# A change to a kernel

A Trainium2 kernel in Tile. Each change is traced through the code before it is run; then its result is given, and at the end why.

## The inputs

From the reference program:

~~~python
kernel_name = 'mk_seq_preln_d2_jaxref_r8_32ae03'
~~~

The reference program's inputs, by name, type and shape:

~~~text
L0_attn_x: float32 [8, 256, 256]
L0_attn_W: float32 [256, 256]
L0_attn_g1: float32 [16]
L0_attn_g2: float32 [16]
L0_attn_g3: float32 [16]
L0_ffn_gate_w: float32 [4, 256]
L0_ffn_w1: float32 [4, 512, 256]
L0_ffn_w3: float32 [4, 512, 256]
L0_ffn_w2: float32 [4, 256, 512]
L0_ffn_sw1: float32 [256, 256]
L0_ffn_sw3: float32 [256, 256]
L0_ffn_sw2: float32 [256, 256]
L1_attn_Wk: float32 [256, 256]
L1_attn_Wv: float32 [256, 256]
L1_attn_Wr: float32 [256, 256]
L1_attn_Wo: float32 [256, 256]
L1_attn_tm_k: float32 [1, 1, 256]
L1_attn_tm_v: float32 [1, 1, 256]
L1_attn_tm_r: float32 [1, 1, 256]
L1_attn_time_decay: float32 [256]
L1_attn_time_first: float32 [256]
L1_attn_ln_g: float32 [256]
L1_attn_ln_b: float32 [256]
L1_ffn_gate_w: float32 [8, 256]
L1_ffn_gate_b: float32 [8]
L1_ffn_w1: float32 [8, 512, 256]
L1_ffn_b1: float32 [8, 512]
L1_ffn_w2: float32 [8, 256, 256]
L1_ffn_b2: float32 [8, 256]
~~~

## The kernel

This version passes the check below. Parts that the changes do not touch are left out, as marked.

~~~python
from contextlib import ExitStack
import concourse.bass as bass
import concourse.tile as tile
from concourse import mybir
from concourse.bass import ds, ts
from concourse.masks import make_identity, make_upper_triangular
from concourse._compat import with_exitstack
F32 = mybir.dt.float32
I32 = mybir.dt.int32
AF = mybir.ActivationFunctionType
ALU = mybir.AluOpType
AX = mybir.AxisListType
ENG = mybir.EngineType
P = 128
B, T, D = 8, 256, 256
NTOK = B * T
NC = D // P
TT = T // P
NH, DH = 16, 16
STRIP = 32
E1, H1, HS = 4, 512, 256
E2, I2 = 8, 256
LN_EPS = 1e-5
RMS_EPS = 1.1920928955078125e-07
ALPHA = 1.702
FLAT = 24.0
GROUPS = (tuple(range(0, 5)), tuple(range(5, 8)))
NTG = max(len(g) for g in GROUPS) * TT
TMK, TMV, TMR, DECAY, FIRST, LNG, LNB = (2 * i for i in range(7))
B1G = 14
B1L = B1G + 2 * E2
NVEC = B1L + 2 * E2
def weave(*streams):
    streams = [[g, n, 0] for g, n in streams]
    while streams:
        s = min(streams, key=lambda s: s[2] / s[1])
        s[2] += 1
        try:
            next(s[0])
        except StopIteration:
            streams.remove(s)
def one_by_one(*gens):
    for g in gens:
        yield from g
def take(gen, n):
    for _ in range(n):
        try:
            next(gen)
        except StopIteration:
            return
        yield
# ... lines 52 to 78 left out
):
    nc = tc.nc
    PSUM = bass.MemoryType.PSUM
    const = ctx.enter_context(tc.tile_pool(name="const", bufs=1))
    xpool = ctx.enter_context(tc.tile_pool(name="x", bufs=1))
    dram = ctx.enter_context(tc.tile_pool(name="dram", bufs=1, space=bass.MemoryType.DRAM))
    slots_of = [P * (2 * TT * len(g) + E2 - 1) for g in GROUPS]
    sent = [dram.tile([n, D], F32, tag=f"sent{k}", name=f"sent{k}") for k, n in enumerate(slots_of)]
    back = [dram.tile([n, D], F32, tag=f"back{k}", name=f"back{k}") for k, n in enumerate(slots_of)]
    xs = []
    for b in range(B):
        t = xpool.tile([P, TT, D], F32, tag=f"x{b}", name=f"x{b}")
        nc.sync.dma_start(out=t, in_=x[ds(b * T, T), :].rearrange("(t p) d -> p t d", p=P))
        xs.append(t)
    ident = const.tile([P, P], F32, tag="ident", name="ident")
    make_identity(nc, ident)
    def filled(name, value, shape=(P, P)):
        t = const.tile(list(shape), F32, tag=name, name=name)
        nc.gpsimd.memset(t, value)
        return t
    ones = filled("ones", 1.0)
    eps_rms = filled("eps_rms", RMS_EPS, (P, 1))
    eps_ln = filled("eps_ln", LN_EPS, (P, 1))
    minus_half = filled("minus_half", -0.5, (P, TT * NH))
    before_w = const.tile([P, P], F32, tag="before_w", name="before_w")
    make_upper_triangular(nc, before_w, val=1.0, diag=False)
    def load(pool, src, shape, pattern, eng, **kw):
        src_name = kw.pop("name")
        t = pool.tile(shape, F32, tag=src_name, name=src_name)
        eng.dma_start(out=t, in_=src.rearrange(pattern, **kw))
        return t
    awt = load(const, attn_wt, [P, NC, D], "(c p) o -> p c o", nc.scalar, p=P, name="awt")
    gv = const.tile([P, 3, DH], F32, tag="gv", name="gv")
    nc.scalar.dma_start(out=gv, in_=g123.partition_broadcast(P))
    aw = load(const, attn_w, [P, NC, D], "(c p) o -> p c o", nc.scalar, p=P, name="aw")
    vec = const.tile([P, NVEC], F32, tag="vec", name="vec")
    nc.scalar.dma_start(out=vec, in_=vecs)
    gw1 = load(const, gate1, [P, NC, E1], "(c p) e -> p c e", nc.scalar, p=P, name="gw1")
    gw2 = load(const, gate2, [P, NC, E2], "(c p) e -> p c e", nc.scalar, p=P, name="gw2")
    gb2 = const.tile([P, E2], F32, tag="gb2", name="gb2")
    nc.scalar.dma_start(out=gb2, in_=gate2_b.partition_broadcast(P))
    b2s = const.tile([E2, D], F32, tag="b2s", name="b2s")
# ... lines 121 to 123 left out
    for n in (E1, E2):
        t = const.tile([P, NTG, n], F32, tag=f"iota{n}", name=f"iota{n}")
# ... lines 126 to 128 left out
    thr = const.tile([P, E2, NTG], F32, tag="thr", name="thr")
    for k in range(NTG):
        nc.gpsimd.memset(thr[:, :, k : k + 1], float(P * k))
    place = const.tile([1, 2 * NTG + E2, E2], F32, tag="place", name="place")
    for j in range(2 * NTG + E2):
        nc.gpsimd.memset(place[:, j : j + 1, :], float(j))
    gq = const.tile([P, DH], F32, tag="gq", name="gq")
    nc.vector.tensor_scalar(gq, gv[:, 0, :], 1.0 / DH**0.5, None, ALU.mult)
    def layer_norm(pool, b, tag, bufs=None):
        st = pool.tile([P, TT, nc.vector.BN_STATS_DIM], F32, tag="st", name="st", bufs=2)
        mv = pool.tile([P, TT, nc.vector.BN_AGGR_DIM], F32, tag="mv", name="mv", bufs=2)
        for t in range(TT):
            nc.vector.bn_stats(st[:, t, :], xs[b][:, t, :])
            nc.vector.bn_aggr(mv[:, t, :], st[:, t, :])
        rs = pool.tile([P, TT], F32, tag="rs", name="rs", bufs=2)
        nc.gpsimd.tensor_tensor(rs, mv[:, :, 1], eps_ln.to_broadcast([P, TT]), ALU.add)
        nc.gpsimd.tensor_tensor(rs, rs, minus_half[:, 0:TT], ALU.pow)
        xn = pool.tile([P, TT, D], F32, tag=tag, name=tag, bufs=bufs)
        for t in range(TT):
            nc.vector.tensor_scalar(
                xn[:, t, :], xs[b][:, t, :], mv[:, t, 0:1], rs[:, t : t + 1], ALU.subtract, ALU.mult
            )
        return xn
    def transposes(xn, ps):
        pt = ps([P, NC, T])
        for c in range(NC):
            for t in range(TT):
                nc.tensor.transpose(pt[:, c, ts(t, P)], xn[:, t, ts(c, P)], ident)
        return pt
    def turned(xn, pool, tag, ps, eng, bufs=None):
        pt = transposes(xn, ps)
        xt = pool.tile([P, NC, T], F32, tag=tag, name=tag, bufs=bufs)
        (eng.copy if eng is nc.scalar else eng.tensor_copy)(xt, pt)
        return xt
    def attention_any():
        with ExitStack() as actx:
            lnp = actx.enter_context(tc.tile_pool(name="ln0", bufs=2))
            psp = actx.enter_context(tc.tile_pool(name="ps0", bufs=4, space=PSUM))
            ap1 = actx.enter_context(tc.tile_pool(name="attn1", bufs=1))
            ap2 = actx.enter_context(tc.tile_pool(name="attn2", bufs=2))
            fp = actx.enter_context(tc.tile_pool(name="f", bufs=14))
            f2p = actx.enter_context(tc.tile_pool(name="f2", bufs=4))
            def ps(shape):
                return psp.tile(shape, F32, tag="ps", name="ps")
            def ps2(shape):
                return psp.tile(shape, F32, tag="ps2", name="ps2")
            def padded(name):
                tiles = []
                for i in range(2):
                    t = ap1.tile([P, TT, NH, STRIP], F32, tag=f"{name}{i}", name=f"{name}{i}")
                    nc.gpsimd.memset(t, 0.0)
                    tiles.append(t)
                return tiles
# ... lines 182 to 185 left out
            for b in range(B):
                xt = turned(layer_norm(lnp, b, "xn"), lnp, "xnT", ps, nc.scalar)
                n = ap1.tile([P, TT, NH, DH], F32, tag=f"n{b}", name=f"n{b}")
                ssq = ap2.tile([P, TT, NH], F32, tag="ssq", name="ssq")
# ... lines 190 to 197 left out
                sq = ap2.tile([P, TT, NH, DH], F32, tag="sq", name="sq", bufs=1)
                nc.scalar.activation(sq, pw4, AF.Square)
                nc.vector.tensor_reduce(ssq, sq, AX.X, ALU.add)
                rr = ap2.tile([P, TT, NH], F32, tag="rr", name="rr")
# ... lines 202 to 205 left out
            def heads_T(src, h0, name):
                pt = ps([P, 2, 2, P])
                for g in range(2):
                    for t in range(2):
                        nc.tensor.transpose(
                            pt[:, g, t, :], src[:, t, h0 + 4 * g : h0 + 4 * g + 4, :], ident
                        )
                to = ap2.tile([P, 2, T], F32, tag=name, name=name)
                nc.vector.tensor_copy(to, pt.rearrange("p g t q -> p g (t q)"))
                return to
# ... lines 216 to 218 left out
                def gain(g):
                    return g.unsqueeze(1).to_broadcast([P, NH, DH])
# ... lines 221 to 230 left out
            def first_pass(b, u, last):
# ... lines 232 to 237 left out
                mneg = ap2.tile([P, 2, 8], F32, tag="mneg", name="mneg")
                rsum = ap2.tile([P, 2, 8], F32, tag="rsum", name="rsum")
                fs = []
                for h in range(8):
# ... lines 242 to 252 left out
                    f = fp.tile([P, 2, T], F32, tag="f", name="f")
# ... lines 254 to 262 left out
                lse = ap2.tile([P, 2, 8], F32, tag="lse", name="lse")
                last = nc.scalar.activation(lse, rsum, AF.Ln)
                nc.vector.tensor_tensor(qp[:, :, h0 : h0 + 8, DH], mneg, lse, ALU.subtract)
                rinv = ap2.tile([P, 2, 8], F32, tag="rinv", name="rinv")
# ... lines 267 to 277 left out
            def second_pass(b, u, kT, fs):
                h0 = u * 8
                qp, vz, vr = (a[b % 2] for a in (qps, vzs, vrs))
                if u == 0:
                    yTs[b] = ap2.tile([P, 2, T], F32, tag="yT", name="yT")
# ... lines 283 to 285 left out
                for odd in range(2):
                    terms = [[] for _ in range(4)]
                    for pair in range(4):
# ... lines 289 to 299 left out
                        f2 = f2p.tile([P, 2, T], F32, tag="f2", name="f2")
# ... lines 301 to 314 left out
                nc.vector.tensor_copy(yT[:, u, :], py)
            def project_heads(b):
                yT = yTs.pop(b)
                po = ps([P, 2, D])
                for t in range(2):
                    for u in range(2):
                        nc.tensor.matmul(
                            po[:, t, :], lhsT=yT[:, u, ts(t, P)], rhs=aw[:, u, :], start=(u == 0), stop=(u == 1)
                        )
                nc.vector.tensor_tensor(xs[b], xs[b], po, ALU.add)
            waiting = None
            for b in range(B):
                prepare(b)
                for u in range(2):
                    kT, fs, last = first_pass(b, u, last)
                    if waiting:
                        second_pass(*waiting)
                        if waiting[1]:
                            project_heads(waiting[0])
                    waiting = (b, u, kT, fs)
            second_pass(*waiting)
            project_heads(waiting[0])
    def attention_bounded(ap1, ap2, ep, fresh):
        minus = ap1.tile([P, 1], F32, tag="minus", name="minus")
        nc.vector.tensor_scalar(minus, bound, -1.0, None, ALU.mult)
        grow = ap1.tile([P, 3, 8, DH], F32, tag="grow", name="grow")
# ... lines 341 to 347 left out
        gcol = ap1.tile([P, 3], F32, tag="gcol", name="gcol")
        nc.vector.tensor_copy(gcol, pg[:, :, 0])
        awg = ap1.tile([P, NC, D], F32, tag="awg", name="awg")
        nc.vector.tensor_scalar(awg, aw, gcol[:, 2:3], None, ALU.mult)
        seq = {}
        def norm(b):
            seq[b] = dict(xT=turned(layer_norm(ap2, b, "xn"), ap2, "xnT", fresh()[0], nc.scalar))
        def project_in(b):
            xt = seq[b]["xT"]
            pw = fresh()[0]([P, TT, D])
            for t in range(TT):
                for c in range(NC):
                    nc.tensor.matmul(
                        pw[:, t, :], lhsT=xt[:, c, ts(t, P)], rhs=awt[:, c, :], start=(c == 0), stop=(c == NC - 1)
                    )
            pw4 = pw.rearrange("p t (h d) -> p t h d", d=DH)
            sq = ap2.tile([P, TT, NH, DH], F32, tag="sq", name="sq", bufs=1)
            nc.scalar.activation(sq, pw4, AF.Square)
            rr = ap2.tile([P, TT, NH], F32, tag="rr", name="rr")
            nc.vector.tensor_reduce(rr, sq, AX.X, ALU.add)
            nc.vector.tensor_scalar(rr, rr, 1.0 / DH, RMS_EPS, ALU.mult, ALU.add)
            nc.gpsimd.tensor_tensor(rr, rr, minus_half.rearrange("p (t h) -> p t h", h=NH), ALU.pow)
            n = ap2.tile([P, TT, NH, DH], F32, tag="n", name="n")
            nc.vector.tensor_tensor(n, pw4, rr.unsqueeze(3).to_broadcast([P, TT, NH, DH]), ALU.mult)
            seq[b]["n"] = n
        def turn(b):
            n = seq[b]["n"]
# ... lines 375 to 378 left out
            kT = ap2.tile([P, 2, T], F32, tag="kT", name="kT")
            nc.scalar.copy(kT, pt)
            qT = ap2.tile([P, 2, 2, T], F32, tag="qT", name="qT")
            for par in range(2):
                nc.vector.tensor_scalar(qT[:, :, par, :], pt, gcol[:, par : par + 1], None, ALU.mult)
            nv = ap2.tile([P, TT, NH, 2 * DH], F32, tag="nv", name="nv")
            for t in range(TT):
                nc.gpsimd.tensor_copy(nv[:, t, :, DH:], n[:, t])
            seq[b].update(
# ... lines 388 to 390 left out
                s=ap2.tile([P, TT, NH], F32, tag="s", name="s"),
                r=ap2.tile([P, TT, NH], F32, tag="r", name="r"),
                yT=ap2.tile([P, 2, 2, T], F32, tag="byT", name="byT"),
            )
        def exponentials(b, u, t, es):
            q = seq[b]
            for p in range(4):
# ... lines 398 to 400 left out
                e = es[t, p] = ep.tile([P, 2, T], F32, tag="e", name="e")
# ... lines 402 to 421 left out
            )
        def values(b, u, t, es):
            q = seq[b]
            if t == 0:
# ... lines 426 to 435 left out
            if t == TT - 1:
                nc.scalar.copy(q["yT"][:, u], q["py"])
        def to_tokens(b, u):
            q = seq[b]
            if u == 0:
                q["y"] = ap2.tile([P, TT, NH, DH], F32, tag="y", name="y")
            y, heads = q["y"], slice(8 * u, 8 * u + 8)
            pz = fresh()[0]([P, TT, 4, 2, 2 * DH])
            for t in range(TT):
                for par in range(2):
                    nc.tensor.transpose(pz[:, t, :, par, :], q["yT"][:, u, par, ts(t, P)], ident)
            z = pz.rearrange("p t k a d -> p t (k a) d")
            for t in range(TT):
                nc.vector.tensor_tensor(
                    y[:, t, heads, :],
                    z[:, t, :, DH:],
                    q["r"][:, t, heads].unsqueeze(2).to_broadcast([P, 8, DH]),
                    ALU.mult,
                )
            nc.vector.tensor_tensor(y[:, :, heads, :], y[:, :, heads, :], z[:, :, :, 0:DH], ALU.add)
        def turn_back(b):
            y = seq[b]["y"].rearrange("p t h d -> p t (h d)")
            seq[b]["yT2"] = turned(y, ap2, "yT2", fresh()[0], nc.scalar)
        def project_heads(b):
            yT = seq.pop(b)["yT2"]
            po = fresh()[0]([P, TT, D])
            for t in range(TT):
                for c in range(NC):
                    nc.tensor.matmul(
                        po[:, t, :], lhsT=yT[:, c, ts(t, P)], rhs=awg[:, c, :], start=(c == 0), stop=(c == NC - 1)
                    )
            nc.vector.tensor_tensor(xs[b], xs[b], po, ALU.add)
        def steps(seqs, after):
            late = {}
            def at(n, f, *args):
                late.setdefault(n, []).append((f, args))
            for i, b in enumerate(seqs):
                n = 4 * i + 4
                at(max(n - 5, 0), norm, b)
                at(max(n - 4, 0), project_in, b)
                at(n - 2, turn, b)
                for u in range(2):
                    es = {}
                    for t in range(TT):
                        at(n + 2 * u + t, exponentials, b, u, t, es)
                        at(n + 2 * u + t + 1, values, b, u, t, es)
                    at(n + 2 * u + 3, to_tokens, b, u)
                at(n + 6, turn_back, b)
                at(n + 7, project_heads, b)
                for k, f in enumerate(after):
                    at(n + 7 + k, f, b)
            order = (norm, turn, exponentials, project_in, to_tokens, values, turn_back, project_heads) + tuple(after)
            for n in range(max(late) + 1):
                for f, args in sorted(late.get(n, []), key=lambda x: order.index(x[0])):
                    f(*args)
                yield
        return steps
    def top_two(pool, p, nt, n, far):
        hots, tops = [], []
        for k in range(2):
            m = pool.tile([P, nt], F32, tag=f"top{k}", name=f"top{k}")
            nc.vector.tensor_reduce(m, p, AX.X, ALU.max)
            eq = pool.tile([P, nt, n], F32, tag="eq", name="eq")
            nc.vector.tensor_tensor(eq, p, m.unsqueeze(2).to_broadcast([P, nt, n]), ALU.is_equal)
            nc.vector.tensor_tensor(eq, eq, iotas[n][:, 0:nt], ALU.mult)
            at = pool.tile([P, nt], F32, tag="at", name="at")
            nc.vector.tensor_reduce(at, eq, AX.X, ALU.min)
            hot = pool.tile([P, nt, n], F32, tag=f"hot{k}", name=f"hot{k}")
# ... lines 504 to 506 left out
            if k == 0:
                rest = pool.tile([P, nt, n], F32, tag="rest", name="rest")
# ... lines 509 to 511 left out
    class Experts:
        def __init__(self, layer, k, weights, lnp, mp, rt, ps, mm):
            self.layer, self.seqs, self.weights = layer, GROUPS[k], weights
            self.lnp, self.mp, self.rt, self.ps, self.mm = lnp, mp, rt, ps, mm
            self.n_experts = (E1, E2)[layer]
            self.nt = TT * len(self.seqs)
            self.n_tiles = 2 * self.nt + self.n_experts - 1
            self.sent, self.back = (d[k][0 : P * self.n_tiles, :] for d in (sent, back))
            self.xns, self.xts = {}, {}
            self.last = self.seqs == GROUPS[-1]
        def norm(self, b):
            if not self.xns:
                self.logit = self.rt.tile([P, self.nt, self.n_experts], F32, tag="logit", name="logit", bufs=2)
            self.xns[b] = layer_norm(self.lnp, b, "xm", bufs=max(len(g) for g in GROUPS))
        def flip(self, b):
            pool, tag, n = (self.lnp, "xmT1", 2) if self.layer else (self.mp, "xmT", max(len(g) for g in GROUPS))
            self.xts[b] = turned(self.xns[b], pool, tag, self.ps, nc.scalar, bufs=n)
        def judge(self, b):
            n, xt, gw, i = self.n_experts, self.xts[b], (gw1, gw2)[self.layer], self.seqs.index(b)
            lg = self.ps([P, TT, n])
            for t in range(TT):
                for c in range(NC):
                    nc.tensor.matmul(
                        lg[:, t, :], lhsT=xt[:, c, ts(t, P)], rhs=gw[:, c, :], start=(c == 0), stop=(c == NC - 1)
                    )
            to = self.logit[:, TT * i : TT * (i + 1), :]
            if self.layer:
                nc.vector.tensor_tensor(to, lg, gb2.unsqueeze(1).to_broadcast([P, TT, n]), ALU.add)
            else:
                nc.vector.tensor_copy(to, lg)
        def choose(self):
            rt, nt, n, logit = self.rt, self.nt, self.n_experts, self.logit
            share = self.share = rt.tile([P, 2, nt], F32, tag="share", name="share", bufs=2)
            if self.layer:
                self.hots, (m1, m2) = top_two(rt, logit, nt, n, 1e38)
                nc.vector.tensor_tensor(share[:, 1, :], m2, m1, ALU.subtract)
                nc.scalar.activation(share[:, 1, :], share[:, 1, :], AF.Exp)
                nc.vector.tensor_scalar(share[:, 0, :], share[:, 1, :], 1.0, None, ALU.add)
                nc.vector.reciprocal(share[:, 0, :], share[:, 0, :])
                nc.vector.tensor_tensor(share[:, 1, :], share[:, 1, :], share[:, 0, :], ALU.mult)
            else:
                m = rt.tile([P, nt], F32, tag="lmax", name="lmax")
                nc.vector.tensor_reduce(m, logit, AX.X, ALU.max)
                nc.vector.tensor_tensor(logit, logit, m.unsqueeze(2).to_broadcast([P, nt, n]), ALU.subtract)
                nc.scalar.activation(logit, logit, AF.Exp)
                tot = rt.tile([P, nt], F32, tag="ptot", name="ptot")
                nc.vector.tensor_reduce(tot, logit, AX.X, ALU.add)
                nc.vector.reciprocal(tot, tot)
                nc.vector.tensor_tensor(logit, logit, tot.unsqueeze(2).to_broadcast([P, nt, n]), ALU.mult)
                self.hots, tops = top_two(rt, logit, nt, n, 2.0)
                for c in range(2):
                    nc.vector.tensor_copy(share[:, c, :], tops[c])
            self.route()
        def route(self):
            rt, nt, n, n_tiles = self.rt, self.nt, self.n_experts, self.n_tiles
            took = rt.tile([P, n, nt], F32, tag="took", name="took")
            nc.vector.tensor_tensor(took.rearrange("p e t -> p t e"), self.hots[0], self.hots[1], ALU.add)
            def flat(a):
                return a.rearrange("p e t -> p (e t)")
            pp = self.ps([P, 2, n * nt])
            nc.tensor.matmul(pp[:, 0, :], lhsT=before_w, rhs=flat(took), start=True, stop=True)
            nc.tensor.matmul(pp[:, 1, :], lhsT=ones, rhs=flat(took), start=True, stop=True)
            tot = rt.tile([P, n, nt], F32, tag="tot2", name="tot2")
            nc.vector.tensor_copy(flat(tot), pp[:, 1, :])
            run = rt.tile([P, n, nt], F32, tag="run", name="run")
            nc.vector.tensor_tensor_scan(flat(run), ones[:, 0 : n * nt], flat(tot), 0.0, ALU.mult, ALU.add)
            nc.vector.tensor_tensor(run, run, tot, ALU.subtract)
            count = rt.tile([P, n], F32, tag="n_e", name="n_e")
            nc.vector.tensor_reduce(count, tot, AX.X, ALU.add)
            over = rt.tile([P, n, nt], F32, tag="over", name="over")
            nc.vector.tensor_tensor(over, count.unsqueeze(2).to_broadcast([P, n, nt]), thr[:, 0:n, 0:nt], ALU.is_gt)
            tiles = rt.tile([P, n], F32, tag="nt_e", name="nt_e")
            nc.vector.tensor_reduce(tiles, over, AX.X, ALU.add)
            last = rt.tile([P, n], F32, tag="last_e", name="last_e")
            nc.vector.tensor_tensor_scan(last, ones[:, 0:n], tiles, 0.0, ALU.mult, ALU.add)
            off = rt.tile([P, n], F32, tag="off", name="off")
            nc.vector.tensor_tensor(off, last, tiles, ALU.subtract)
            nc.vector.scalar_tensor_tensor(off, off, float(P), run[:, :, 0], ALU.mult, ALU.subtract)
            nc.vector.tensor_tensor(flat(run), flat(run), pp[:, 0, :], ALU.add)
            nc.vector.tensor_tensor(run, run, off.unsqueeze(2).to_broadcast([P, n, nt]), ALU.add)
            self.slots = []
            for k, hot in enumerate(self.hots):
                pick = rt.tile([P, nt, n], F32, tag="pick", name="pick")
                nc.vector.tensor_tensor(pick, hot, run.rearrange("p e t -> p t e"), ALU.mult)
                at = rt.tile([P, nt], F32, tag="slot_f", name="slot_f")
                nc.vector.tensor_reduce(at, pick, AX.X, ALU.add)
                slot = rt.tile([P, nt], I32, tag=f"slot{k}", name=f"slot{k}", bufs=2)
                nc.vector.tensor_copy(slot, at)
                self.slots.append(slot)
            gone = rt.tile([1, n_tiles, n], F32, tag="gone", name="gone")
            nc.vector.tensor_tensor(
                gone, last[0:1].unsqueeze(1).to_broadcast([1, n_tiles, n]), place[:, 0:n_tiles, 0:n], ALU.is_le
            )
            whose_f = rt.tile([1, n_tiles], F32, tag="whose_f", name="whose_f")
            nc.vector.tensor_reduce(whose_f, gone, AX.X, ALU.add)
            nc.vector.tensor_scalar(whose_f, whose_f, float(n - 1), None, ALU.min)
            self.whose = rt.tile([1, n_tiles], I32, tag="whose", name="whose", bufs=2)
            nc.vector.tensor_copy(self.whose, whose_f)
        def index(self, k, t):
            return bass.IndirectOffsetOnAxis(ap=self.slots[k][:, t : t + 1], axis=0)
        def sends(self):
            counts["sends"] += 1
            group = f"sends{counts['sends']}"
            n = 0
            for t in range(self.nt):
                for k in range(2):
                    inst = nc.gpsimd.indirect_dma_start(
                        out=self.sent, out_offset=self.index(k, t), in_=self.xns[self.seqs[t // TT]][:, t % TT, :], in_offset=None
                    ).ins
                    if n:
                        tc.declare_no_dep(inst, group=group, reason="disjoint rows")
                    tc.add_to_no_dep_group(group, inst)
                    n += 1
                yield
        def shared(self):
            rt, ps, mm = self.rt, self.ps, self.mm
            if self.layer:
                nt, n, share = self.nt, self.n_experts, self.share
                comb = rt.tile([P, nt, n], F32, tag="comb", name="comb")
                for k in range(2):
                    nc.vector.tensor_tensor(
                        self.hots[k], self.hots[k], share[:, k, :].unsqueeze(2).to_broadcast([P, nt, n]), ALU.mult
                    )
                nc.vector.tensor_tensor(comb, self.hots[0], self.hots[1], ALU.add)
                nc.vector.tensor_scalar(share, share, 1.0 / ALPHA, None, ALU.mult)
            for i, b in enumerate(self.seqs):
                po = mm([P, TT, D])
                if self.layer:
                    pt = ps([E2, T])
                    for t in range(TT):
                        nc.tensor.transpose(pt[:, ts(t, P)], comb[:, TT * i + t, :], ident)
                    combT = self.mp.tile([E2, T], F32, tag="combT", name="combT", bufs=1)
                    nc.scalar.copy(combT, pt)
                    for t in range(TT):
                        nc.tensor.matmul(po[:, t, :], lhsT=combT[:, ts(t, P)], rhs=b2s, start=True, stop=True)
                else:
                    xt = self.xts[b]
                    pu, pg = mm([P, HS // P, T]), mm([P, HS // P, T])
                    for pp, w in ((pu, self.weights[3]), (pg, self.weights[4])):
                        for h in range(HS // P):
                            for c in range(NC):
                                nc.tensor.matmul(
                                    pp[:, h, :], lhsT=w[:, c, ts(h, P)], rhs=xt[:, c, :], start=(c == 0), stop=(c == NC - 1)
                                )
                    s = self.mp.tile([P, HS // P, T], F32, tag="h", name="hs", bufs=3)
                    nc.scalar.activation(s, pu, AF.Silu)
                    nc.vector.tensor_tensor(s, s, pg, ALU.mult)
                    for t in range(TT):
                        for h in range(HS // P):
                            nc.tensor.matmul(
                                po[:, t, :], lhsT=s[:, h, ts(t, P)], rhs=self.weights[5][:, h, :], start=(h == 0), stop=(h == HS // P - 1)
                            )
                nc.vector.tensor_tensor(xs[b], xs[b], po, ALU.add)
                yield
        def tiles(self):
            mp, ps, mm, n_tiles, whose = self.mp, self.ps, self.mm, self.n_tiles, self.whose
            xgs, xgTs, hs, hTs, experts = {}, {}, {}, {}, {}
            def fetch(j):
                xgs[j] = mp.tile([P, D], F32, tag="xg", name="xg", bufs=4)
                nc.sync.dma_start(out=xgs[j], in_=self.sent[ts(j, P), :])
            def flip(src, n, tag):
                pt = ps([P, n, P])
                for c in range(n):
                    nc.tensor.transpose(pt[:, c, :], src[:, ts(c, P)], ident)
                to = mp.tile([P, n, P], F32, tag=tag, name=tag)
                nc.scalar.copy(to, pt)
                return to
            def times(lhsT, w, e, n, cols):
                po = mm([P, cols])
                for c in range(n):
                    nc.tensor.matmul(
                        po.unsqueeze(1), lhsT=lhsT[:, c, :], rhs=w[:, ds(e, 1), c, :], start=(c == 0), stop=(c == n - 1)
                    )
                return po
            def up(j):
                at = whose[0:1, j : j + 1]
                e = experts[j] = nc.tensor.value_load(at, min_val=0, max_val=self.n_experts - 1)
                xgT = xgTs.pop(j)
                if self.layer:
                    e_dve = nc.vector.value_load(at, min_val=0, max_val=self.n_experts - 1)
                    ph = times(xgT, self.weights[0], e, NC, 2 * I2)
                    hb = mp.tile([P, 2 * I2], F32, tag="hb", name="hb")
                    nc.vector.tensor_tensor(hb.unsqueeze(1), ph.unsqueeze(1), self.weights[2][:, ds(e_dve, 1), :], ALU.add)
                    s = hs[j] = mp.tile([P, I2], F32, tag="h", name="h", bufs=3)
                    nc.scalar.activation(s, hb[:, 0:I2], AF.Silu, scale=ALPHA)
                    (nc.vector if self.last else nc.gpsimd).tensor_tensor(s, s, hb[:, I2:], ALU.mult)
                else:
                    pu = times(xgT, self.weights[0], e, NC, H1)
                    s = hs[j] = mp.tile([P, H1], F32, tag="h", name="h", bufs=3)
                    nc.scalar.activation(s, pu, AF.Silu)
                    pg = times(xgT, self.weights[2], e, NC, H1)
                    nc.vector.tensor_tensor(s, s, pg, ALU.mult)
            def down(j):
                py = times(hTs.pop(j), self.weights[1], experts.pop(j), n_hidden, D)
                yg = mp.tile([P, D], F32, tag="yg", name="yg", bufs=3)
                nc.vector.tensor_copy(yg, py)
                nc.sync.dma_start(out=self.back[ts(j, P), :], in_=yg)
            n_hidden = (H1, I2)[self.layer] // P
            for j in range(3):
                fetch(j)
            xgTs[0] = flip(xgs.pop(0), NC, "xgT")
            for j in range(n_tiles + 2):
                if j + 3 < n_tiles:
                    fetch(j + 3)
                if j + 1 < n_tiles:
                    xgTs[j + 1] = flip(xgs.pop(j + 1), NC, "xgT")
                if j < n_tiles:
                    up(j)
                if 1 <= j <= n_tiles:
                    hTs[j - 1] = flip(hs.pop(j - 1), n_hidden, "hT")
                if j >= 2:
                    down(j - 2)
                yield
        def combine(self):
            for i, b in enumerate(self.seqs):
                for t in range(TT):
                    for k in range(2):
                        at = TT * i + t
                        y = self.mp.tile([P, D], F32, tag="y", name="y", bufs=4)
                        nc.gpsimd.indirect_dma_start(
                            out=y, out_offset=None, in_=self.back, in_offset=self.index(k, at)
                        )
                        nc.vector.scalar_tensor_tensor(
                            xs[b][:, t, :], y, self.share[:, k, at : at + 1], xs[b][:, t, :], ALU.mult, ALU.add
                        )
                if self.layer:
                    nc.sync.dma_start(out=out[ds(b * T, T), :].rearrange("(t p) d -> p t d", p=P), in_=xs[b])
                yield
    def time_mixing(rp, rp1, wkv_w, ps, pk):
        edecay = rp1.tile([P, NC], F32, tag="edecay", name="edecay")
        nc.scalar.activation(edecay, vec[:, DECAY : DECAY + NC], AF.Exp)
        nc.vector.tensor_scalar(edecay, edecay, -1.0, None, ALU.mult)
        half = rp1.tile([P, 2 * NC], F32, tag="half", name="half")
        nc.vector.tensor_scalar(half, vec[:, LNG : LNG + 2 * NC], 0.5, None, ALU.mult)
        def shifted(name, before):
            t = rp.tile([P, NC, T + 1], F32, tag=name, name=name)
            nc.vector.memset(t[:, :, 0:1], before)
            return t
        def new(name, n=1, **kw):
            t = rp.tile([P, n, NC, T] if n > 1 else [P, NC, T], F32, tag=name, name=name, **kw)
            return t
        def tt(o, a, b, op, eng=None):
            (eng or nc.vector).tensor_tensor(o, a, b, op)
        def rwkv(b):
# ... lines 756 to 784 left out
            for c in range(NC):
                nc.vector.tensor_tensor_scan(
                    pp[:, c, 1:], edecay[:, c : c + 1].to_broadcast([P, T]), k[:, c, :], -1e38, ALU.add, ALU.max
                )
            yield
            ex, e1 = new("ex", 3), new("e1")
            d = new("d")
            tt(d, k, pp[:, :, 0:T], ALU.subtract)
            for c in range(NC):
# ... lines 794 to 822 left out
            st = rp.tile([P, TT, nc.vector.BN_STATS_DIM], F32, tag="st", name="st", bufs=2)
            mv = rp.tile([P, TT, nc.vector.BN_AGGR_DIM], F32, tag="mv", name="mv", bufs=2)
            rs = rp.tile([P, TT], F32, tag="rs", name="rs", bufs=2)
# ... lines 826 to 830 left out
            z = rp.tile([P, TT, D], F32, tag="z", name="z", bufs=1)
# ... lines 832 to 850 left out
            yield
        def steps(seqs, done=lambda b: None):
            running, waiting = [], list(seqs)
            while running or waiting:
                if waiting and (not running or (len(running) == 1 and running[0][1] >= 4)):
                    running.append([rwkv(waiting[0]), 0, waiting.pop(0)])
                for r in list(running):
                    r[1] += 1
                    try:
                        next(r[0])
                    except StopIteration:
                        running.remove(r)
                        done(r[2])
                    else:
                        yield
        return steps
    counts = {"sends": 0}
    def weights_0(pool):
        w1s = pool.tile([P, E1, NC, H1], F32, tag="w1s", name="w1s")
        w3s = pool.tile([P, E1, NC, H1], F32, tag="w3s", name="w3s")
        w2s = pool.tile([P, E1, H1 // P, D], F32, tag="w2s", name="w2s")
# ... lines 872 to 882 left out
    def weights_1(pool, ps):
        v1s = pool.tile([P, E2, NC, 2 * I2], F32, tag="v1s", name="v1s")
        v2s = pool.tile([P, E2, I2 // P, D], F32, tag="v2s", name="v2s")
        b1rows = pool.tile([P, E2, 2 * I2], F32, tag="b1rows", name="b1rows")
        b1t = ps([4 * E2, P])
        nc.tensor.transpose(b1t, vec[:, B1G : B1G + 4 * E2], ident)
        b1c = pool.tile([4 * E2, P], F32, tag="b1c", name="b1c")
        nc.vector.tensor_copy(b1c, b1t)
        b1d = dram.tile([2, E2, NC, P], F32, tag="b1d", name="b1d")
        nc.sync.dma_start(out=b1d.rearrange("g e c p -> (g e c) p"), in_=b1c)
        for e in range(E2):
            nc.sync.dma_start(out=v1s[:, e, :, 0:I2], in_=v1g[e].rearrange("(c p) h -> p c h", p=P))
            nc.sync.dma_start(out=v1s[:, e, :, I2:], in_=v1l[e].rearrange("(c p) h -> p c h", p=P))
            nc.sync.dma_start(out=v2s[:, e], in_=v2[e].rearrange("(c p) d -> p c d", p=P))
        for g in range(2):
            nc.sync.dma_start(
                out=b1rows[:, :, g * I2 : (g + 1) * I2],
                in_=b1d[g].rearrange("e c p -> e (c p)").partition_broadcast(P),
            )
        nc.vector.tensor_scalar(b1rows[:, :, I2:], b1rows[:, :, I2:], 1.0, None, ALU.add)
        return v1s, v2s, b1rows
    def layers(is_bounded):
        with ExitStack() as pctx, ExitStack() as ctx0, ExitStack() as actx:
            wp = ctx0.enter_context(tc.tile_pool(name="w1p", bufs=1, side="right"))
            w0 = weights_0(wp)
            mp = ctx0.enter_context(tc.tile_pool(name="moe0", bufs=2, side="right"))
            rt = pctx.enter_context(tc.tile_pool(name="route", bufs=1))
            lnp = pctx.enter_context(tc.tile_pool(name="ln", bufs=2))
            psum = {}
            def bank(tag):
                def fresh(shape):
                    return psum["pool"].tile(shape, F32, tag=tag, name=tag, bufs=psum[tag])
                return fresh
            mm, ps, sc = bank("mm"), bank("ps"), bank("sc")
            one, two = (Experts(0, k, w0, lnp, mp, rt, ps, mm) for k in range(2))
            with ExitStack() as p1:
                psum.update(pool=p1.enter_context(tc.tile_pool(name="p1", bufs=1, space=PSUM)), ps=4, sc=4)
                if is_bounded:
                    ap1 = actx.enter_context(tc.tile_pool(name="battn1", bufs=1))
                    ap2 = actx.enter_context(tc.tile_pool(name="battn2", bufs=2))
                    ep = actx.enter_context(tc.tile_pool(name="e", bufs=9))
                    steps = attention_bounded(ap1, ap2, ep, lambda: (ps, sc))
                    with tc.manual_schedule(engines={ENG.PE}):
                        for _ in steps(GROUPS[0], (one.norm, one.flip, one.judge)):
                            pass
                else:
                    for b in GROUPS[0]:
                        one.norm(b), one.flip(b), one.judge(b)
            with ExitStack() as p2:
                psum.update(pool=p2.enter_context(tc.tile_pool(name="p2", bufs=1, space=PSUM)), mm=2, ps=3, sc=3)
                one.choose()
                tiles = one.tiles()
                if is_bounded:
                    attention = steps(GROUPS[1], (two.norm, two.flip, two.judge))
                    with tc.manual_schedule(engines={ENG.PE}):
                        weave((one.sends(), 10), (take(attention, 6), 6), (one.shared(), 5))
                        weave((take(tiles, 12), 12), (attention, 13))
                    actx.close()
                else:
                    weave((one.sends(), 10), (one.shared(), 5))
                    weave((take(tiles, 12), 12))
                    for b in GROUPS[1]:
                        two.norm(b), two.flip(b), two.judge(b)
            psum.update(
                pool=pctx.enter_context(tc.tile_pool(name="p3", bufs=1, space=PSUM)), mm=3, ps=2, sc=3
            )
            two.choose()
            weave((two.sends(), 6), (tiles, 13))
            rw = pctx.enter_context(tc.tile_pool(name="rw", bufs=1))
            wkv_w = [
                load(rw, w, [P, NC, D], "(c p) o -> p c o", nc.sync, p=P, name=f"rw{i}")
                for i, w in enumerate((wk, wv, wr, wo))
            ]
            rp = pctx.enter_context(tc.tile_pool(name="rwkv", bufs=2))
            mixing = time_mixing(rp, rw, wkv_w, ps, sc)
            three, four = (Experts(1, k, None, lnp, None, rt, ps, mm) for k in range(2))
            def norm_of(experts):
                def f(b):
                    experts.norm(b), experts.flip(b), experts.judge(b)
                return f
            tiles = two.tiles()
            weave((one.combine(), 5), (two.shared(), 3), (take(tiles, 2), 2))
            weave((mixing(GROUPS[0], norm_of(three)), 36), (tiles, 15))
            three.choose()
            weave((two.combine(), 3))
            ctx0.close()
            wp = pctx.enter_context(tc.tile_pool(name="w2p", bufs=1, side="right"))
            w1_ = weights_1(wp, ps)
            mp = pctx.enter_context(tc.tile_pool(name="moe1", bufs=2, side="right"))
            for m in (three, four):
                m.weights, m.mp = w1_, mp
            ahead = mixing(GROUPS[1], norm_of(four))
            weave((three.sends(), 10), (three.shared(), 5), (take(ahead, 6), 6))
            tiles = three.tiles()
            weave((take(tiles, 17), 17), (ahead, 16))
            four.choose()
            weave((take(tiles, 3), 3))
            weave((four.sends(), 6), (four.shared(), 3), (tiles, 9))
            weave((three.combine(), 5), (four.tiles(), 21))
            weave((four.combine(), 3))
    gg = const.tile([P, DH], F32, tag="gg", name="gg")
    nc.vector.tensor_tensor(gg, gq, gv[:, 1, :], ALU.mult)
    bound = const.tile([P, 1], F32, tag="bound", name="bound")
    both = const.tile([P, 2, DH], F32, tag="both", name="both")
# ... lines 987 to 990 left out
    flat_f = const.tile([P, 1], F32, tag="flat_f", name="flat_f")
    nc.vector.tensor_scalar(flat_f, bound, FLAT, None, ALU.is_le)
    flat = const.tile([P, 1], I32, tag="flat", name="flat")
# ... lines 994 to 1000 left out
def kernel(**inputs):
# ... lines 1002 to 1005 left out
    def T_(name):
        return np.swapaxes(a[name], -1, -2)
    def chan(v):
        v = v.reshape(-1, NC, P)
        return v.reshape(-1, P).T
# ... lines 1011 to 1041 left out
    arrays, args = {}, []
    for name, v in ins:
        v = np.ascontiguousarray(v)
        arrays[f"in_{name}_dram"] = v
        args.append(
            nc.dram_tensor(f"in_{name}_dram", v.shape, mybir.dt.from_np(v.dtype), kind="ExternalInput").ap()
        )
    args.append(nc.dram_tensor("out_0_dram", (NTOK, D), F32, kind="ExternalOutput").ap())
# ... lines 1050 to 1054 left out
~~~

## The check

Each version is built for the chip and then run in the instruction-level simulator with its race detector on. The run must end, and the outputs must be finite and agree with the reference within bounds. A version can fail by a data race, a semaphore race, a deadlock, NaN or inf, wrong values, a read of memory that it has not written, or a refusal by the build. The simulator fills memory that was never written with NaN and refuses most reads of bytes that still belong to an earlier tile. Tile gives a tile its slot at its first write; tiles of one tag take their slots in the order in which the code first writes them, while other ready work may be reordered; a deadlock over slots is found when the kernel is built. The race detector takes semaphore waits and drains, with what follows from them, as order. Queue order serves between TensorE's matmuls and transposes, except in the row-tile case below; on another engine it does not order a compute instruction's write after an earlier compute instruction's read, whatever the distance. It also counts as data races, when nothing orders them, two engines on one PSUM bank and 32-partition quadrant, reads included; two matmuls from different row tiles of one tiling mode into one bank and quadrant; and two Pool instructions in which different Q7 cores both read or both write the same 16 partitions, the cores being counted from each operand's start partition. A wait on an engine's compute instruction covers its earlier compute instructions. Most reads of SBUF or PSUM bytes last written under another tensor's name are refused, padding included.

## Change 1, to the kernel above

~~~diff
--- before.py
+++ after.py
@@ -99,7 +99,7 @@
     ones = filled("ones", 1.0)
     eps_rms = filled("eps_rms", RMS_EPS, (P, 1))
     eps_ln = filled("eps_ln", LN_EPS, (P, 1))
-    minus_half = filled("minus_half", -0.5, (P, TT * NH))
+    minus_half = filled("minus_half", -0.5, (P, TT))
     before_w = const.tile([P, P], F32, tag="before_w", name="before_w")
     make_upper_triangular(nc, before_w, val=1.0, diag=False)
     def load(pool, src, shape, pattern, eng, **kw):
@@ -107,9 +107,9 @@
         t = pool.tile(shape, F32, tag=src_name, name=src_name)
         eng.dma_start(out=t, in_=src.rearrange(pattern, **kw))
         return t
-    awt = load(const, attn_wt, [P, NC, D], "(c p) o -> p c o", nc.scalar, p=P, name="awt")
     gv = const.tile([P, 3, DH], F32, tag="gv", name="gv")
     nc.scalar.dma_start(out=gv, in_=g123.partition_broadcast(P))
+    awt = load(const, attn_wt, [P, NC, D], "(c p) o -> p c o", nc.scalar, p=P, name="awt")
     aw = load(const, attn_w, [P, NC, D], "(c p) o -> p c o", nc.scalar, p=P, name="aw")
     vec = const.tile([P, NVEC], F32, tag="vec", name="vec")
     nc.scalar.dma_start(out=vec, in_=vecs)
@@ -351,7 +351,7 @@
         nc.vector.tensor_scalar(awg, aw, gcol[:, 2:3], None, ALU.mult)
         seq = {}
         def norm(b):
-            seq[b] = dict(xT=turned(layer_norm(ap2, b, "xn"), ap2, "xnT", fresh()[0], nc.scalar))
+            seq[b] = dict(xT=turned(layer_norm(ap2, b, "xn", bufs=1), ap2, "xnT", fresh()[0], nc.scalar, bufs=1))
         def project_in(b):
             xt = seq[b]["xT"]
             pw = fresh()[0]([P, TT, D])
@@ -363,10 +363,16 @@
             pw4 = pw.rearrange("p t (h d) -> p t h d", d=DH)
             sq = ap2.tile([P, TT, NH, DH], F32, tag="sq", name="sq", bufs=1)
             nc.scalar.activation(sq, pw4, AF.Square)
+            ms = ap2.tile([P, TT, NH], F32, tag="ms", name="ms")
+            nc.vector.tensor_reduce(ms, sq, AX.X, ALU.add)
+            nc.vector.tensor_scalar(ms, ms, 1.0 / DH, RMS_EPS, ALU.mult, ALU.add)
             rr = ap2.tile([P, TT, NH], F32, tag="rr", name="rr")
-            nc.vector.tensor_reduce(rr, sq, AX.X, ALU.add)
-            nc.vector.tensor_scalar(rr, rr, 1.0 / DH, RMS_EPS, ALU.mult, ALU.add)
-            nc.gpsimd.tensor_tensor(rr, rr, minus_half.rearrange("p (t h) -> p t h", h=NH), ALU.pow)
+            nc.scalar.activation(rr, ms, AF.Ln)
+            nc.scalar.activation(rr, rr, AF.Exp, scale=-0.5)
+            r3 = ap2.tile([P, TT, NH], F32, tag="r3", name="r3")
+            nc.vector.tensor_tensor(r3, rr, rr, ALU.mult)
+            nc.vector.scalar_tensor_tensor(r3, r3, -0.5, ms, ALU.mult, ALU.mult)
+            nc.vector.scalar_tensor_tensor(rr, r3, 1.5, rr, ALU.add, ALU.mult)
             n = ap2.tile([P, TT, NH, DH], F32, tag="n", name="n")
             nc.vector.tensor_tensor(n, pw4, rr.unsqueeze(3).to_broadcast([P, TT, NH, DH]), ALU.mult)
             seq[b]["n"] = n
@@ -438,7 +444,7 @@
         def to_tokens(b, u):
             q = seq[b]
             if u == 0:
-                q["y"] = ap2.tile([P, TT, NH, DH], F32, tag="y", name="y")
+                q["y"] = ap2.tile([P, TT, NH, DH], F32, tag="y", name="y", bufs=1)
             y, heads = q["y"], slice(8 * u, 8 * u + 8)
             pz = fresh()[0]([P, TT, 4, 2, 2 * DH])
             for t in range(TT):
@@ -455,7 +461,7 @@
             nc.vector.tensor_tensor(y[:, :, heads, :], y[:, :, heads, :], z[:, :, :, 0:DH], ALU.add)
         def turn_back(b):
             y = seq[b]["y"].rearrange("p t h d -> p t (h d)")
-            seq[b]["yT2"] = turned(y, ap2, "yT2", fresh()[0], nc.scalar)
+            seq[b]["yT2"] = turned(y, ap2, "yT2", fresh()[0], nc.scalar, bufs=1)
         def project_heads(b):
             yT = seq.pop(b)["yT2"]
             po = fresh()[0]([P, TT, D])
@@ -482,11 +488,19 @@
                     at(n + 2 * u + 3, to_tokens, b, u)
                 at(n + 6, turn_back, b)
                 at(n + 7, project_heads, b)
-                for k, f in enumerate(after):
-                    at(n + 7 + k, f, b)
-            order = (norm, turn, exponentials, project_in, to_tokens, values, turn_back, project_heads) + tuple(after)
+                m = after[b]
+                at(n + 7, m.norm, b)
+                at(n + 8, m.flip, b)
+                at(n + 9, m.judge, b)
+                if b == m.seqs[-1]:
+                    at(n + 9, m.choose)
+            mine = (norm, turn, exponentials, project_in, to_tokens, values, turn_back, project_heads)
+            order = [f.__name__ for f in mine] + ["take norm", "take flip", "take judge", "take choose"]
+            def rank(call):
+                f = call[0]
+                return order.index(f.__name__ if f in mine else "take " + f.__name__)
             for n in range(max(late) + 1):
-                for f, args in sorted(late.get(n, []), key=lambda x: order.index(x[0])):
+                for f, args in sorted(late.get(n, []), key=rank):
                     f(*args)
                 yield
         return steps
@@ -519,10 +533,15 @@
             self.sent, self.back = (d[k][0 : P * self.n_tiles, :] for d in (sent, back))
             self.xns, self.xts = {}, {}
             self.last = self.seqs == GROUPS[-1]
+            self.chosen = False
+        def take_in(self, b):
+            self.norm(b), self.flip(b), self.judge(b)
+            if b == self.seqs[-1]:
+                self.choose()
         def norm(self, b):
             if not self.xns:
                 self.logit = self.rt.tile([P, self.nt, self.n_experts], F32, tag="logit", name="logit", bufs=2)
-            self.xns[b] = layer_norm(self.lnp, b, "xm", bufs=max(len(g) for g in GROUPS))
+            self.xns[b] = layer_norm(self.lnp, b, "xm", bufs=B)
         def flip(self, b):
             pool, tag, n = (self.lnp, "xmT1", 2) if self.layer else (self.mp, "xmT", max(len(g) for g in GROUPS))
             self.xts[b] = turned(self.xns[b], pool, tag, self.ps, nc.scalar, bufs=n)
@@ -562,6 +581,7 @@
                 for c in range(2):
                     nc.vector.tensor_copy(share[:, c, :], tops[c])
             self.route()
+            self.chosen = True
         def route(self):
             rt, nt, n, n_tiles = self.rt, self.nt, self.n_experts, self.n_tiles
             took = rt.tile([P, n, nt], F32, tag="took", name="took")
@@ -704,7 +724,10 @@
             def down(j):
                 py = times(hTs.pop(j), self.weights[1], experts.pop(j), n_hidden, D)
                 yg = mp.tile([P, D], F32, tag="yg", name="yg", bufs=3)
-                nc.vector.tensor_copy(yg, py)
+                if self.layer:
+                    nc.vector.tensor_copy(yg, py)
+                else:
+                    nc.scalar.copy(yg, py)
                 nc.sync.dma_start(out=self.back[ts(j, P), :], in_=yg)
             n_hidden = (H1, I2)[self.layer] // P
             for j in range(3):
@@ -787,7 +810,7 @@
                     pp[:, c, 1:], edecay[:, c : c + 1].to_broadcast([P, T]), k[:, c, :], -1e38, ALU.add, ALU.max
                 )
             yield
-            ex, e1 = new("ex", 3), new("e1")
+            ex, e1 = new("ex", 3, bufs=1), new("e1")
             d = new("d")
             tt(d, k, pp[:, :, 0:T], ALU.subtract)
             for c in range(NC):
@@ -915,6 +938,7 @@
                 return fresh
             mm, ps, sc = bank("mm"), bank("ps"), bank("sc")
             one, two = (Experts(0, k, w0, lnp, mp, rt, ps, mm) for k in range(2))
+            group_of = {b: m for m in (one, two) for b in m.seqs}
             with ExitStack() as p1:
                 psum.update(pool=p1.enter_context(tc.tile_pool(name="p1", bufs=1, space=PSUM)), ps=4, sc=4)
                 if is_bounded:
@@ -922,62 +946,48 @@
                     ap2 = actx.enter_context(tc.tile_pool(name="battn2", bufs=2))
                     ep = actx.enter_context(tc.tile_pool(name="e", bufs=9))
                     steps = attention_bounded(ap1, ap2, ep, lambda: (ps, sc))
+                    one.mm = ps
                     with tc.manual_schedule(engines={ENG.PE}):
-                        for _ in steps(GROUPS[0], (one.norm, one.flip, one.judge)):
-                            pass
-                else:
-                    for b in GROUPS[0]:
-                        one.norm(b), one.flip(b), one.judge(b)
-            with ExitStack() as p2:
-                psum.update(pool=p2.enter_context(tc.tile_pool(name="p2", bufs=1, space=PSUM)), mm=2, ps=3, sc=3)
-                one.choose()
-                tiles = one.tiles()
-                if is_bounded:
-                    attention = steps(GROUPS[1], (two.norm, two.flip, two.judge))
-                    with tc.manual_schedule(engines={ENG.PE}):
-                        weave((one.sends(), 10), (take(attention, 6), 6), (one.shared(), 5))
-                        weave((take(tiles, 12), 12), (attention, 13))
+                        attention = steps(range(B), group_of)
+                        while not one.chosen:
+                            next(attention)
+                        weave((one.sends(), 10), (attention, 12), (one.shared(), 5))
+                    one.mm = mm
                     actx.close()
                 else:
-                    weave((one.sends(), 10), (one.shared(), 5))
-                    weave((take(tiles, 12), 12))
-                    for b in GROUPS[1]:
-                        two.norm(b), two.flip(b), two.judge(b)
+                    for b in range(B):
+                        group_of[b].take_in(b)
             psum.update(
                 pool=pctx.enter_context(tc.tile_pool(name="p3", bufs=1, space=PSUM)), mm=3, ps=2, sc=3
             )
-            two.choose()
-            weave((two.sends(), 6), (tiles, 13))
+            if not is_bounded:
+                weave((one.sends(), 10), (one.shared(), 5))
+            weave((two.sends(), 6), (one.tiles(), 25), (two.shared(), 3))
             rw = pctx.enter_context(tc.tile_pool(name="rw", bufs=1))
             wkv_w = [
                 load(rw, w, [P, NC, D], "(c p) o -> p c o", nc.sync, p=P, name=f"rw{i}")
                 for i, w in enumerate((wk, wv, wr, wo))
             ]
             rp = pctx.enter_context(tc.tile_pool(name="rwkv", bufs=2))
-            mixing = time_mixing(rp, rw, wkv_w, ps, sc)
             three, four = (Experts(1, k, None, lnp, None, rt, ps, mm) for k in range(2))
-            def norm_of(experts):
-                def f(b):
-                    experts.norm(b), experts.flip(b), experts.judge(b)
-                return f
+            group_of = {b: m for m in (three, four) for b in m.seqs}
+            mixing = time_mixing(rp, rw, wkv_w, ps, sc)(range(B), lambda b: group_of[b].take_in(b))
             tiles = two.tiles()
-            weave((one.combine(), 5), (two.shared(), 3), (take(tiles, 2), 2))
-            weave((mixing(GROUPS[0], norm_of(three)), 36), (tiles, 15))
-            three.choose()
-            weave((two.combine(), 3))
+            weave((one.combine(), 5), (take(tiles, 2), 2))
+            weave((take(mixing, 18), 18), (tiles, 15))
+            weave((take(mixing, 3), 3), (two.combine(), 3))
             ctx0.close()
             wp = pctx.enter_context(tc.tile_pool(name="w2p", bufs=1, side="right"))
             w1_ = weights_1(wp, ps)
             mp = pctx.enter_context(tc.tile_pool(name="moe1", bufs=2, side="right"))
             for m in (three, four):
                 m.weights, m.mp = w1_, mp
-            ahead = mixing(GROUPS[1], norm_of(four))
-            weave((three.sends(), 10), (three.shared(), 5), (take(ahead, 6), 6))
+            while not three.chosen:
+                next(mixing)
+            weave((three.sends(), 10), (three.shared(), 5), (take(mixing, 12), 12))
             tiles = three.tiles()
-            weave((take(tiles, 17), 17), (ahead, 16))
-            four.choose()
-            weave((take(tiles, 3), 3))
-            weave((four.sends(), 6), (four.shared(), 3), (tiles, 9))
+            weave((take(tiles, 8), 8), (mixing, 12))
+            weave((four.sends(), 6), (four.shared(), 3), (tiles, 21))
             weave((three.combine(), 5), (four.tiles(), 21))
             weave((four.combine(), 3))
     gg = const.tile([P, DH], F32, tag="gg", name="gg")
~~~

### Trace

1. The diff, hunk by hunk.
- `minus_half` shrinks from [P,32] to [P,2].
- The `gv` load moves ahead of the `awt` load on the scalar queue.
- `norm`: tags `xn` and `xnT` go to one slot.
- `project_in`: new tiles `ms` and `r3` [P,2,16]; the Pool `pow` becomes Ln, Exp and three vector ops.
- Tags `y` and `yT2` go to one slot.
- `steps`: `after` becomes a dict, `choose` is placed at n+9, and calls are ranked by name.
- `Experts`: new `chosen` and `take_in`; tag `xm` goes from 5 to 8 slots. Tag `xmT` stays at 5.
- `down`: in layer 0 the PSUM copy into `yg` moves to ScalarE.
- rwkv: tag `ex` goes to one slot.
- `layers`: pool p2 is removed; all eight sequences are taken in under p1; `one.mm = ps` during attention; the weaves are reordered.

2. `minus_half`. The printed reader left is `minus_half[:, 0:TT]`, two columns, which fits. Lines 202 to 205 and 826 to 830 are left out, so any reader there is unknown. The load swap touches two separate tiles, each with its own writer.

3. The new rsqrt. `ms` = mean square + eps > 0, so Ln is finite. `rr` = exp(-0.5 ln ms). Then `r3` = rr², `r3` = -0.5·rr²·ms, and `rr` = (r3 + 1.5)·rr, which is one Newton step for ms^-0.5. `ms` is written by the reduce and `r3` by the multiply before either is read. All operands are SBUF fp32 from partition 0. The scalar neighbours (Square, copies) touch other tiles, and Tile orders `rr` between the two engines.

4. Single slots under the fixed PE order, with n = 4i+4.
- `xn`/`xnT`: `norm(b)` is at n-5 and `project_in(b)` at n-4. For b=0 both are at step 0 with `norm` ranked first; b=1 is at 3 and 4; b=7 at 27 and 28. Each reader precedes the next writer.
- `y`: written at n+3 and n+5, read at n+6, next written at n+7 (7, 9, 10, then 11).
- `yT2`: written at n+6, read at n+7, next written at n+10.
No cycle forms.

5. SBUF per partition. `xm` grows 3 × 2048 = 6144 B; `ms` and `r3` add 512 B. Attention gives back 4 × 2048 = 8192 B. In the rwkv phase `ex` gives back 3·2·256·4 = 6144 B, equal to the growth of `xm`. Neither phase grows. The full total cannot be formed.

6. Bounded branch, tag `xmT` with 5 slots. The last reader of `xts[b]` is `shared`: `xt = self.xts[b]`. For b=4, n=20, so `judge` and then `choose` run at step 29 and the `while` loop stops. Steps 30 to 41 remain, 12 in all, matching `(attention, 12)`. The weave order is: send, step 30, shared(0), step 31, send, step 32. `two.flip(5)` is at 24+8 = 32, after shared(0) has read slot 0. `flip(6)` at step 36 needs the attention ratio 6/12 to be the smallest, so shared(1) and shared(2), at ratios 0.2 and 0.4, are already traced. `flip(7)` at 40 finds a slot too. With `one.mm = ps`, `pu` and `pg` are written first and freed after Silu and the multiply; `po` takes its slot at its first write. That is three of the four `ps` slots at most. What `values` holds across steps is left out. On the printed lines this branch closes.

7. Unbounded branch, same tag. The loop is now `for b in range(B): group_of[b].take_in(b)`, inside `with ExitStack() as p1`.
- b=0 to 4: `flip` writes five `xmT` tiles and all five slots are taken. `judge` reads them, but `one.shared()` is still to read each.
- b=5: the transposes write a p1 `ps` tile. `nc.scalar.copy(xt, pt)` needs a sixth `xmT` slot.
- A slot frees only after shared(0) runs its matmuls with `rhs=xt[:, c, :]`.
- That call is `weave((one.sends(), 10), (one.shared(), 5))`, now placed after `psum.update(pool=... "p3" ...)`. In this branch `one.mm` is `mm`, so `pu` and `pg` are tiles of p3.

Can shared(0) be pulled ahead of the blocked copy? p3 is declared with mm=3, ps=2, sc=3. The Trainium skill, "PSUM — Partial Sum Buffer", gives eight banks per partition, so 3+2+3 banks is all of PSUM and p3 covers the four `ps` banks of p1. p3 is opened only once p1 has closed, on p1's space. p1 still has the `pt` of flip(5) unread, and its tiles for judge(5), flip(6), judge(6), flip(7), judge(7) and `two.route` come behind it in tag order, the first of them waiting on `xts[5]`.

The cycle is: copy of flip(5) → `xmT` slot → shared(0) matmuls → p3 banks → end of p1 → copy of flip(5). The old code ran `one.shared()` before `two.flip` in this branch. The removed p2 block carried that order, and only `xm` was raised to `B` to make up for its loss. The lines that call `layers` (994 to 1000) are left out. The printed code keeps both branches and computes `flat` on the chip, so the choice is a run-time one and this branch is part of the build whatever the inputs are.

8. `nc.scalar.copy(yg, py)`. ScalarE may read PSUM, and this `py` has no other reader. `yg` is fully written before its DMA.

9. `two.shared()` beside `one.tiles()`. Tag `h` has 3 slots: `tiles` holds one across a yield and two inside a step, and `shared` frees its own before it yields. `mm` has three slots for `pu`, `pg` and `po`. `xts[5..7]` have their reader traced here.

10. Mixing order. `one.combine()` is exhausted before the first `take(mixing, 18)`. `two.combine()` is finished by about yield 21. The old weights, 36 yields for five sequences and 22 for three, give roughly seven yields each. With at most two running, rwkv(5) starts only after four have ended, after yield 28, later than the combine of `xs[5]`. The yields of rwkv and the life of `ex` are partly left out, so the single `ex` slot cannot be closed from the printed lines.

11. Routing tags with two slots (`share`, `slot0`, `slot1`, `whose`, `logit`). `three.choose` follows `one.combine` and `one.tiles`; `four.choose` follows `two.combine`. `take_in` for layer 1 uses `lnp`, `rt` and `ps` only, so `mp=None` is harmless. `four.sends()` starts after `(mixing, 12)` is run to its end, so `four.slots` exists. `three.tiles` yields 27+2 = 29 = 8+21 times.

12. Weighing. The arithmetic, the single slots in attention and the space balance close. The slot cycle of step 7 holds on every schedule as long as p3 waits for p1's banks, and a deadlock over slots is found at build, before any simulation. Below it rank a hidden reader of the shrunk `minus_half`, which would be a build refusal, and the `ex` slot. The forecast is a deadlock on tag `xmT` in the unbounded branch.

Verdict before the run: it deadlocks (chance of passing: 17 in 100).

### Result

The version deadlocked.

~~~text
DeadlockException: Deadlock detected!
Tile x3_13460 (needed by I-13461, InstMemset from kernel.py::771) is waiting for a slot of tag 'x3' (without tag= or offset=, a tile's tag is its name) of pool 'rwkv' (bufs=2); all of that tag's slots are held by x3_12759, x3_13038.
Tile pp_13587 (needed by I-13588, InstMemset from kernel.py::771) is waiting for a slot of tag 'pp' (without tag= or offset=, a tile's tag is its name) of pool 'rwkv' (bufs=2); all of that tag's slots are held by pp_12879, pp_13220.
Tile aa_13589 (needed by I-13590, InstMemset from kernel.py::771) is waiting for a slot of tag 'aa' (without tag= or offset=, a tile's tag is its name) of pool 'rwkv' (bufs=2); all of that tag's slots are held by aa_12881, aa_13222.
Tile bb_13591 (needed by I-13592, InstMemset from kernel.py::771) is waiting for a slot of tag 'bb' (without tag= or offset=, a tile's tag is its name) of pool 'rwkv' (bufs=2); all of that tag's slots are held by bb_12883, bb_13224.
Tile xmT_11257 (needed by I-11258, InstTensorCopy from kernel.py::161) is waiting for a slot of tag 'xmT' (without tag= or offset=, a tile's tag is its name) of pool 'moe0' (bufs=5); all of that tag's slots are held by xmT_11058, xmT_11083, xmT_11108, xmT_11133, xmT_11158.
Tile xg_11608 (needed by I-11609, InstDMACopy from kernel.py::691) is waiting for a slot of tag 'xg' (without tag= or offset=, a tile's tag is its name) of pool 'moe0' (bufs=4); all of that tag's slots are held by xg_11553, xg_11555, xg_11557, xg_11564.
If the tiles on a line above must be live at the same time, raise bufs= for their tag or give some of them another tag.
  line 1060, in kernel: with tile.TileContext(nc) as tc:
~~~

## Trying a fix

Step 7 found it: `xmT_11257`, the sixth `xmT` tile, waits on five slots of 'moe0' (bufs=5), held from `xmT_11058` to `xmT_11158` for `one.shared()`, which is traced after p1. The `xg`, `x3`, `pp`, `aa` and `bb` lines likely follow from it.

~~~diff
--- before.py
+++ after.py
@@ -956,11 +956,14 @@
                     actx.close()
                 else:
-                    for b in range(B):
-                        group_of[b].take_in(b)
+                    for b in GROUPS[0]:
+                        one.take_in(b)
+                    one.mm = ps
+                    weave((one.sends(), 10), (one.shared(), 5))
+                    one.mm = mm
+                    for b in GROUPS[1]:
+                        two.take_in(b)
             psum.update(
                 pool=pctx.enter_context(tc.tile_pool(name="p3", bufs=1, space=PSUM)), mm=3, ps=2, sc=3
             )
-            if not is_bounded:
-                weave((one.sends(), 10), (one.shared(), 5))
             weave((two.sends(), 6), (one.tiles(), 25), (two.shared(), 3))
             rw = pctx.enter_context(tc.tile_pool(name="rw", bufs=1))
~~~

All five `xmT` tiles now have their last reader traced under p1 before `two.take_in` asks for a sixth, and no byte is added. `pu`, `pg` and `po` take at most three of the four `ps` banks. `one.mm` returns to `mm` before `one.tiles()`. The remaining risk is a fault that the deadlock hid: the single `ex` slot, whose readers are partly left out, or a race in the simulator. Chance of passing: 80 in 100.

The patched version passed the check.

The run confirms that reading the five `xmT` tiles before the sixth clears the deadlock; the patched version was not run on a chip. It cures the fault. It puts all five sequences of `one.shared()` ahead of `two.flip` on tag `ps`, although the sixth `xmT` tile needs only one of the five slots. The unbounded branch gives up taking in all eight sequences before `one.shared()`. In the forecast, "at most three of the four `ps` banks" counts the tiles of one sequence; tiles of neighbouring sequences were not counted.

## Why change 1 failed

The rule that decides is that a tag needs as many slots as it has tiles that must be live together, and that a tile stays live until its last reader has run. The message states the first half. Step 7 adds the PSUM link, which the message does not name and which stays likely.

Before the change, the unbounded branch traced `one.shared()` ahead of `two.flip`, so the five slots sufficed.

On a chip. The build stops while the instructions are being ordered, so no program exists and nothing reaches a chip.

The trace in hindsight. Step 7 decided it. The link through p3's banks is not named by the message and stays likely: the patched version changes both the pool of `pu`, `pg` and `po` and the order, so it does not isolate that link. Step 7 inferred from left-out lines that both branches are built; the pass after a patch that leaves the bounded branch's order as it was agrees with that. The patched version keeps `minus_half` at (P, TT), `ex` at one slot and the bounded weave, which settles the doubts of steps 2, 6 and 10 for this check. Step 10's seven yields per sequence was an estimate from the weave weights.

To carry over. When a reordering moves the producers of a second group ahead of the last readers of the first, count the live tiles of every tag against its `bufs` in each branch that is built, and check whether the reader that would free a slot needs a PSUM pool opened on banks the blocked work still holds.
